# A change to a kernel

A Trainium2 kernel in raw Bass. Each change is traced through the code before it is run; then its result is given, and at the end why.

## The inputs

From the reference program:

~~~python
kernel_name = 'mk_metaformer_d2_conv_nhwc512_r4_b62b75'
~~~

The reference program's inputs, by name, type and shape:

~~~text
x: float32 [2, 16, 64, 128]
L0_conv_pos_bias: float32 [8, 64, 7]
L0_conv_W_qkv: float32 [128, 384]
L0_conv_W_out: float32 [128, 128]
L0_ffn_gate_w: float32 [8, 128]
L0_ffn_gate_b: float32 [8]
L0_ffn_sw1: float32 [2, 512, 128]
L0_ffn_sb1: float32 [2, 512]
L0_ffn_sw2: float32 [2, 128, 512]
L0_ffn_sb2: float32 [2, 128]
L0_ffn_rw1: float32 [8, 512, 128]
L0_ffn_rb1: float32 [8, 512]
L0_ffn_rw2: float32 [8, 128, 512]
L0_ffn_rb2: float32 [8, 128]
L1_conv_mask: float32 [1, 16, 1, 64, 64]
L1_conv_Wq: float32 [128, 128]
L1_conv_bq: float32 [128]
L1_conv_Wk: float32 [128, 128]
L1_conv_bk: float32 [128]
L1_conv_Wv: float32 [128, 128]
L1_conv_bv: float32 [128]
L1_conv_Wp: float32 [128, 128]
L1_conv_bp: float32 [128]
L1_conv_pos_bias: float32 [8, 64, 64]
L1_ffn_gate_w: float32 [8, 128]
L1_ffn_base_w1: float32 [8, 256, 128]
L1_ffn_spline_w1: float32 [8, 256, 128, 8]
L1_ffn_scaler_w1: float32 [8, 256, 128]
L1_ffn_base_w2: float32 [8, 256, 128]
L1_ffn_spline_w2: float32 [8, 256, 128, 8]
L1_ffn_scaler_w2: float32 [8, 256, 128]
L1_ffn_base_w3: float32 [8, 128, 256]
L1_ffn_spline_w3: float32 [8, 128, 256, 8]
L1_ffn_scaler_w3: float32 [8, 128, 256]
~~~

## The kernel

This version passes the check below. Parts that the changes do not touch are left out, as marked.

~~~python
from contextlib import ExitStack
import concourse.bass as bass
import numpy as np
from concourse import mybir
F32 = mybir.dt.float32
U32 = mybir.dt.uint32
F32R = mybir.dt.float32r
I32 = mybir.dt.int32
ACT = mybir.ActivationFunctionType
ALU = mybir.AluOpType
X = mybir.AxisListType.X
P = 128
TOKENS = 2048
TILES = TOKENS // P
GROUP = 4
TURNS = TILES // GROUP
HEADS = 8
DK = 16
PAIRS = HEADS // 2
BLK = 64
NEIGH = 3
FAR = -1.0e30
WINDOWS = 16
EXPERTS = 8
# ... lines 25 to 39 left out
SLOT_TILES = CHOICES * TOKENS // P + EXPERTS - 1
SPARE = P
PAIRED = CHOICES * TILES
KNOTS_PER_UNIT = 2.5
# ... lines 44 to 47 left out
C_ID = 0
C_HEAD = C_ID + P
C_HALF = C_HEAD + HEADS
C_UPPER = C_HALF + 2
# ... lines 52 to 58 left out
C_END = C_SPARE + 1
class Count:
    def __init__(self, sem, per_turn, credit=0):
        self.sem, self.per_turn, self.credit = sem, per_turn, credit
    def give_credit(self, eng):
        eng.sem_inc(self.sem, self.credit)
    def wait(self, eng, turn, n):
        eng.wait_ge(self.sem, turn * self.per_turn + (self.credit + n))
class TileCount:
    def __init__(self, sem, times=1, unroll=2, before=2):
        self.sem, self.times, self.unroll = sem, times, unroll
        self.credit = before * times
    def give_credit(self, eng):
        eng.sem_inc(self.sem, self.credit)
    def wait(self, eng, turn, n, part=None):
        done = self.times if part is None else part + 1
        eng.wait_ge(self.sem, turn * (self.unroll * self.times) + (n * self.times + done + self.credit))
class Chain:
    def __init__(self, eng, sem, turn=0, per_turn=0, done=0):
        self.eng, self.sem, self.turn, self.per_turn, self.done = eng, sem, turn, per_turn, done
    def after(self, ins):
        ins.then_inc(self.sem, 1)
        self.done += 1
        self.eng.wait_ge(self.sem, self.turn * self.per_turn + self.done if self.per_turn else self.done)
def layer_norm_stats(sb, sem, tag, x_sb, eps, stats=None, arrivals=None):
    taken = stats is not None
    if not taken:
        stats = sb(f"{tag}_stats", [P, TILES, 6])
    moments = sb(f"{tag}_moments", [P, TILES, 2])
    dev = sb(f"{tag}_dev", [P, TILES])
    rstd = sb(f"{tag}_rstd", [P, TILES])
    s_stats, s_mom, s_dev, s_rstd = (sem(f"{tag}_{n}") for n in ("s_stats", "s_mom", "s_dev", "s_rstd"))
    def vector(eng):
        if not taken:
            for t in range(TILES):
                if arrivals is not None and t % GROUP == 0:
                    eng.wait_ge(arrivals[t // GROUP], 16)
                eng.bn_stats(stats[:, t, :], x_sb[:, t, :]).then_inc(s_stats, 1)
        for t in range(TILES):
            if not taken:
                eng.wait_ge(s_stats, t + 1)
            eng.bn_aggr(moments[:, t, :], stats[:, t, :]).then_inc(s_mom, 1)
        eng.wait_ge(s_mom, TILES)
        eng.tensor_scalar(dev[:, :], moments[:, :, 1], eps, None, ALU.add).then_inc(s_mom, 1)
        eng.wait_ge(s_dev, 1)
        eng.reciprocal(rstd[:, :], dev[:, :]).then_inc(s_rstd, 1)
        eng.wait_ge(s_rstd, 1)
    def scalar(eng):
        eng.preload_act_table(ACT.Sqrt)
        eng.wait_ge(s_mom, TILES + 1)
        eng.activation(dev[:, :], dev[:, :], ACT.Sqrt).then_inc(s_dev, 1)
# ... lines 110 to 120 stand in the diff
            return own.enter_context(nc.sbuf_tensor(f"{tag}_{name}", shape, dt))
        def two(name, shape):
            return [sb(f"{name}{i}", shape) for i in range(2)]
        def ps(name, shape):
            return own.enter_context(nc.psum_tensor(f"{tag}_{name}", shape, F32))
# ... lines 126 to 422 stand in the diff
    level = sb(f"{tag}_level", shape)
    rank = sb(f"{tag}_rank", [P, TILES, EXPERTS])
    other = scores.unsqueeze(2).to_broadcast(shape)
    own = scores.unsqueeze(3).to_broadcast(shape)
    first = earlier.rearrange("p (a b) -> p a b", b=EXPERTS).unsqueeze(1).to_broadcast(shape)
    eng.tensor_tensor(above[:, :, :, :], other, own, ALU.is_gt)
    chain.after(eng.tensor_tensor(level[:, :, :, :], other, own, ALU.is_equal))
    chain.after(eng.tensor_tensor(level[:, :, :, :], level[:, :, :, :], first, ALU.mult))
    chain.after(eng.tensor_tensor(above[:, :, :, :], above[:, :, :, :], level[:, :, :, :], ALU.add))
    chain.after(eng.tensor_reduce(rank[:, :, :], above[:, :, :, :], X, ALU.add))
    return rank
def gelu_experts(nc, ctx, x_sb, consts, d, pool_work, to_clear, stats):
    ident = consts[:, C_ID:C_ID + P]
    with ExitStack() as own:
        def sb(name, shape, dt=F32):
            return own.enter_context(nc.sbuf_tensor(f"f0_{name}", shape, dt))
        def ps(name, shape):
            return own.enter_context(nc.psum_tensor(f"f0_{name}", shape, F32))
        def sem(name):
            return ctx.enter_context(nc.semaphore(f"f0_{name}"))
        ALL = EXPERTS + SHARED
        moments, rstd, stats_vector, stats_scalar = layer_norm_stats(sb, sem, "ln", x_sb, 1e-5, stats)
        xn = sb("xn", [P, TILES, P])
# ... lines 446 to 448 left out
        probs = sb("probs", [P, TILES, EXPERTS])
        top = sb("top", [P, TILES])
        mix = sb("mix", [P, TILES, ALL])
# ... lines 452 to 457 left out
        ps_up = [ps(f"ps_up{i}", [P, GROUP * P]) for i in range(4)]
        ps_dn = [ps(f"ps_dn{i}", [P, GROUP, P]) for i in range(2)]
        ps_free = [ps(f"ps_free{i}", [P, GROUP, P]) for i in range(2)]
# ... lines 461 to 464 left out
        STEPS = 2 * TURNS
# ... lines 466 to 469 left out
        normed = sem("normed")
        turned = sem("turned")
# ... lines 472 to 475 left out
        mixed = sem("mixed")
# ... lines 477 to 483 left out
        measured = sem("measured")
# ... lines 485 to 487 left out
        added = Count(sem("added"), STEPS * GROUP, credit=2 * GROUP)
        cols = Count(sem("cols"), 2)
# ... lines 490 to 492 left out
        with nc.Block() as block:
# ... lines 494 to 505 left out
            def _(eng):
# ... lines 507 to 509 left out
                for g in range(TURNS + 1):
                    if g >= 1:
                        eng.wait_ge(turned_out, g)
                    if g < TURNS:
                        for t in range(GROUP):
                            eng.wait_ge(normed, g * GROUP + t + 1)
                            mm = eng.transpose(ps_t[:, t, :], xn[:, g * GROUP + t, :], ident)
                        mm.then_inc(turned, 1)
                    if g >= 1:
                        for t in range((g - 1) * GROUP, g * GROUP):
                            mm = eng.matmul(ps_g[:, t, :], nT[:, t, :], gate[:, 0:EXPERTS], start=True, stop=True)
                mm.then_inc(gated, 1)
                def turn_mix(g):
                    eng.wait_ge(mixed, 1)
                    if g >= 1:
                        eng.wait_ge(mixT_out, g)
                    for t in range(GROUP):
                        mm = eng.transpose(ps_t[0:ALL, t, :], mix[:, g * GROUP + t, :], ident)
                    mm.then_inc(mixT_mm, 1)
                def output_biases(g):
# ... lines 530 to 532 left out
                    for t in range(GROUP):
                        mm = eng.matmul(ps_free[g % 2][:, t, :], mixT[:, g * GROUP + t, :], b2[:, :],
                                        start=True, stop=True)
                    mm.then_inc(b2_mm, 1)
                def go_up(i, s):
# ... lines 538 to 540 left out
                    for c in range(CH0):
                        acted.wait(eng, i, s * CH0 + c + 1 - 4)
                        for j, (wj, nj) in enumerate(PARTS):
                            mm = eng.matmul(ps_up[c][:, :], w_parts[a][wj][:, c * P:(c + 1) * P],
                                            n_parts[nj][:, g * GROUP:(g + 1) * GROUP, :],
                                            start=(j == 0), stop=(j == len(PARTS) - 1))
                        mm.then_inc(up.sem, 1)
                def go_down(i, s):
                    a, g = divmod(s, TURNS)
                    acted.wait(eng, i, (s + 1) * CH0)
                    added.wait(eng, i, (s - 1) * GROUP)
                    for t in range(GROUP):
                        for c in range(CH0):
                            mm = eng.matmul(ps_dn[s % 2][:, t, :], hid[s % 2][:, c, t * P:(t + 1) * P],
                                            wt[a][:, FF0 + c * P:FF0 + (c + 1) * P],
                                            start=(c == 0), stop=(c == CH0 - 1))
                    mm.then_inc(down.sem, 1)
# ... lines 558 to 573 left out
            def _(eng):
                down.give_credit(eng)
                stats_scalar(eng)
                for g in range(TURNS):
                    eng.wait_ge(turned, g + 1)
# ... lines 579 to 581 left out
                eng.activation(probs[:, :, :], probs[:, :, :], ACT.Exp).then_inc(s_exp, 1)
                eng.preload_act_table(ACT.Gelu)
                def pair_of_experts(i):
                    for s in range(STEPS):
                        a = s // TURNS
                        down.wait(eng, i, s - 1)
                        for c in range(CH0):
                            up.wait(eng, i, s * CH0 + c + 1)
                            eng.activation(hid[s % 2][:, c, :], ps_up[c][:, :], ACT.Gelu,
                                           bias=wt[a][:, 2 * FF0 + c:2 * FF0 + c + 1]).then_inc(acted.sem, 1)
# ... lines 592 to 604 left out
            def _(eng):
                stats_vector(eng)
                for t in range(TILES):
                    eng.tensor_scalar(xn[:, t, :], x_sb[:, t, :], moments[:, t, 0:1], rstd[:, t:t + 1],
                                      ALU.subtract, ALU.mult).then_inc(normed, 1)
# ... lines 610 to 654 left out
                def measure(s):
                    added.wait(eng, HALF - 1, (s + 1) * GROUP)
                    for t in range((s - TURNS) * GROUP, (s - TURNS + 1) * GROUP):
                        eng.bn_stats(stats[:, t, :], x_sb[:, t, :]).then_inc(measured, 1)
# ... lines 659 to 692 left out
    def work(eng):
        eng.dma_start(pos1[:, :, :], d["pos1"]).then_inc(s_tab, 16)
        eng.dma_start(mask1[:, :, :], d["mask1"]).then_inc(s_tab, 16)
        eng.wait_ge(s_tab, 32)
        shape = [P, PAIRS, 2, BLK]
        for n in range(WINDOWS // 2):
            eng.tensor_tensor(window_bias[:, n, :, :].rearrange("p (h b) k -> p h b k", b=2),
                              pos1[:, :, :].unsqueeze(2).to_broadcast(shape),
                              mask1[:, 2 * n:2 * n + 2, :].unsqueeze(1).to_broadcast(shape), ALU.add)\
               .then_inc(s_added, 1)
        with eng.Fori(0, EXPERTS // 2) as i:
            for a in range(2):
                at = bass.ds(2 * i + a, 1)
                eng.dma_start(raw[a][:, :], d["experts1"][at, :, :]).then_inc(loaded[a].sem, 16)
                eng.dma_start(scal[a][:, :], d["scalers1"][at, :, :]).then_inc(loaded[a].sem, 16)
            for a in range(2):
                loaded[a].wait(eng, i, 32)
                eng.sem_inc(gate, 1)
                first = raw[a][:, 0:BASES * 2 * FF1].rearrange("p (c o) -> p c o", c=BASES)
                eng.tensor_tensor(first, first, scal[a][:, 0:SCAL12].unsqueeze(1)
                                  .to_broadcast([P, BASES, 2 * FF1]), ALU.mult).then_inc(scaled.sem, 1)
                last = raw[a][:, W12:].rearrange("p (k c o) -> p k c o", k=CH1, c=FEAT)
                eng.tensor_tensor(last[:, :, 0:BASES, :], last[:, :, 0:BASES, :],
                                  scal[a][:, SCAL12:].rearrange("p (k o) -> p k o", k=CH1)
                                  .unsqueeze(2).to_broadcast([P, CH1, BASES, P]), ALU.mult)\
                   .then_inc(scaled.sem, 1)
                scaled.wait(eng, i, 2 * a + 1)
                eng.tensor_tensor(first[:, 0:FOLDS, :], first[:, 0:FOLDS, :], first[:, FOLDS:, :], ALU.subtract)\
                   .then_inc(prepared.sem, 1)
                scaled.wait(eng, i, 2 * a + 2)
                for k in range(CH1):
                    eng.tensor_tensor(last[:, k, 0:FOLDS, :], last[:, k, 0:FOLDS, :], last[:, k, FOLDS:BASES, :],
                                      ALU.subtract).then_inc(prepared.sem, 1)
                prepared.wait(eng, i, 3 * a + 3)
                rows = bass.ds((2 * i + a) * P, P)
                eng.dma_start(w12_dram[rows, :], raw[a][:, 0:W12]).then_inc(stored[a].sem, 16)
                eng.dma_start(w3_dram[rows, :], raw[a][:, W12:]).then_inc(stored[a].sem, 16)
            for a in range(2):
                stored[a].wait(eng, i, 32)
        eng.wait_ge(s_added, WINDOWS // 2)
# ... lines 733 to 736 left out
def route(nc, ctx, x_sb, consts, d, normed_dram, out, slots, lots, stats):
    ident = consts[:, C_ID:C_ID + P]
    with ExitStack() as own:
        def sb(name, shape, dt=F32):
            return own.enter_context(nc.sbuf_tensor(f"rt_{name}", shape, dt))
        def ps(name, shape):
            return own.enter_context(nc.psum_tensor(f"rt_{name}", shape, F32))
        def sem(name):
            return ctx.enter_context(nc.semaphore(f"rt_{name}"))
        moments, rstd, stats_vector, stats_scalar = layer_norm_stats(sb, sem, "ln", x_sb, 1e-5, stats)
        wide = [P, TILES, EXPERTS]
        xn = sb("xn", [P, TILES, P])
# ... lines 749 to 756 left out
        total = sb("total", wide)
# ... lines 758 to 760 left out
        before = sb("before", [P, EXPERTS, EXPERTS])
# ... lines 762 to 781 left out
        normed = sem("normed")
        turned = sem("turned")
# ... lines 784 to 935 left out
    def wait(self, eng, turn, n):
        eng.wait_ge(self.sems[n % 2], turn * 16 + (16 * (n // 2 + 1) + self.credit))
def spline_experts(nc, ctx, consts, ident, normed_dram, out, w12_dram, w3_dram, slots, lots):
    with ExitStack() as own:
        def sb(name, shape, dt=F32):
            return own.enter_context(nc.sbuf_tensor(f"kan_{name}", shape, dt))
        def ps(name, shape):
            return own.enter_context(nc.psum_tensor(f"kan_{name}", shape, F32))
        def sem(name):
            return ctx.enter_context(nc.semaphore(f"kan_{name}"))
# ... lines 946 to 948 left out
        def count(name, times=1):
# ... lines 950 to 977 left out
        px.turned = count("xturned")
        ps_x = [ps(f"ps_x{i}", [P, P]) for i in range(2)]
# ... lines 980 to 993 left out
        LAST = SLOT_TILES - 1
# ... lines 995 to 1009 left out
        with nc.Block() as block:
# ... lines 1011 to 1042 left out
                def step(turn, n):
                    fetch12(turn, n + 2)
                    if exists(turn, n - 2):
                        fetch3(turn, n)
# ... lines 1047 to 1051 left out
                def turn_x(turn, n):
                    if exists(turn, n):
                        in_x.wait(eng, turn, n)
                        px.copied.wait(eng, turn, n - 2)
                        eng.transpose(ps_x[n % 2][:, :], slot_x[n % 2][:, :], ident).then_inc(px.turned.sem, 1)
# ... lines 1057 to 1088 left out
                def step(turn, n):
                    layer3(turn, n - 2)
                    turn_x(turn, n + 3)
                    layers12(turn, n + 1)
# ... lines 1093 to 1096 left out
            def _(eng):
# ... lines 1098 to 1109 left out
                def distances(part, turn, n):
                    part.spread.wait(eng, turn, n)
                    t = part.t[n % 2][:, :, :]
                    eng.activation(t, t, ACT.Abs, bias=minus_reach).then_inc(part.dist.sem, 1)
                def squares(part, turn, n):
                    part.inside.wait(eng, turn, n)
                    part.summed.wait(eng, turn, n - 1)
# ... lines 1117 to 1124 left out
                def x_spread(turn, n):
                    if exists(turn, n):
                        px.turned.wait(eng, turn, n)
                        px.ready.wait(eng, turn, n - 2)
                        eng.activation(px.u[n % 2][:, :], ps_x[n % 2][:, :], ACT.Copy).then_inc(px.copied.sem, 1)
# ... lines 1130 to 1139 left out
                def half(turn, n):
                    px.used.wait(eng, turn, n)
                    ph.copied.wait(eng, turn, n - 1)
                    eng.activation(h1[:, :], ps_h[n % 2][:, 0:CH1, :], ACT.Copy).then_inc(h1_ok.sem, 1)
# ... lines 1144 to 1157 left out
                def step(turn, n):
                    half(turn, n)
                    x_squares(turn, n + 2)
                    x_silu(turn, n + 2)
                    x_spread(turn, n + 3)
                    x_distances(turn, n + 3)
                    store(turn, n - 2)
                    spread(ph, turn, n)
                    distances(ph, turn, n)
                    silu(ph, turn, n)
                    squares(ph, turn, n)
# ... lines 1169 to 1172 left out
            def _(eng):
# ... lines 1174 to 1179 left out
                def inside(part, turn, n):
                    part.dist.wait(eng, turn, n)
                    t = part.t[n % 2][:, :, :]
                    eng.tensor_scalar(t, t, REACH, REACH, ALU.min, ALU.subtract).then_inc(part.inside.sem, 1)
                def bases(part, turn, n):
# ... lines 1185 to 1187 left out
                    eng.scalar_tensor_tensor(near, t, 1.0, near, ALU.add, ALU.mult).then_inc(part.cubed.sem, 1)
                    part.used.wait(eng, turn, n - 2)
                    part.cubed.wait(eng, turn, n)
                    eng.scalar_tensor_tensor(part.f[n % 2][:, FOLDS:, :], near, 0.0, far, ALU.min, ALU.subtract)\
                       .then_inc(part.summed.sem, 1)
                    part.summed.wait(eng, turn, n)
                    for j in range(FOLDS):
                        ins = eng.scalar_tensor_tensor(part.f[n % 2][:, j, :], part.u[n % 2][:, :],
                                                       (FIRST_MIDDLE + j) / KNOTS_PER_UNIT,
                                                       part.f[n % 2][:, FOLDS + j, :], ALU.is_lt, ALU.mult)
                    ins.then_inc(part.ready.sem, 1)
# ... lines 1199 to 1217 left out
                def step(turn, n):
                    product(turn, n)
                    x_bases(turn, n + 2)
                    x_inside(turn, n + 3)
                    inside(ph, turn, n)
                    bases(ph, turn, n)
                tiles(eng, step)
            @block.gpsimd
            def _(eng):
                for c in (tokens_ok, slots_ok, out_y):
                    c.give_credit(eng)
                def gather_x(turn, n):
                    if exists(turn, n):
                        px.turned.wait(eng, turn, n - 2)
# ... lines 1232 to 1236 left out
                        eng.indirect_dma_start(out=slot_x[n % 2][:, :], out_offset=None, in_=normed_dram,
                                               in_offset=bass.IndirectOffsetOnAxis(ap=tokens_x[n % 2][:, 0:1], axis=0))\
                           .then_inc(in_x.of(n), 16)
                def slots_of(turn, n):
                    if exists(turn, n):
                        eng.tensor_copy(slots_y[n % 2][:, :].unsqueeze(1), slots[:, bass.ds(2 * turn + n, 1), :])\
# ... lines 1243 to 1247 left out
                def scatter_y(turn, n):
                    if exists(turn, n):
# ... lines 1250 to 1252 left out
                        eng.indirect_dma_start(
                            out=out, out_offset=bass.IndirectOffsetOnAxis(ap=slots_y[n % 2][:, 0:1], axis=0),
                            in_=y_sb[n % 2][:, :], in_offset=None, compute_op=ALU.add).then_inc(scattered.sem, 16)
                for n in range(4):
                    gather_x(0, n)
                def step(turn, n):
                    landed_y(turn, n - 3)
                    slots_of(turn, n - 1)
                    gather_x(turn, n + 4)
                    scatter_y(turn, n - 2)
                tiles(eng, step)
# ... lines 1264 to 1268 left out
def build(nc, d, out, stop=9):
    with ExitStack() as ctx:
        def sb(name, shape, dt=F32):
            return ctx.enter_context(nc.sbuf_tensor(name, shape, dt))
        def sem(name):
            return ctx.enter_context(nc.semaphore(name))
        x_sb = sb("x_sb", [P, TILES, P])
        consts = sb("consts", [P, C_END])
        ident = consts[:, C_ID:C_ID + P]
# ... lines 1278 to 1287 left out
        with ExitStack() as own:
            bias0 = own.enter_context(nc.sbuf_tensor("bias0", [P, HEADS, BLK], F32))
            pads0 = own.enter_context(nc.sbuf_tensor("pads0", [P, HEADS, 2 * NEIGH], F32))
            filled = sem("filled")
            def load0(eng):
                for g in range(TURNS):
                    at = slice(g * GROUP, (g + 1) * GROUP)
                    eng.dma_start(x_sb[:, at, :], d["x"].rearrange("(t p) c -> p t c", p=P)[:, at, :])\
                       .then_inc(s_x[g], 16)
                eng.dma_start(consts[:, :], d["consts"]).then_inc(s_c, 16)
                eng.dma_start(w0_sb[:, :], d["w0"]).then_inc(s_w0, 16)
                eng.dma_start(bias0[:, :, :], d["bias0"]).then_inc(s_w0, 16)
                eng.dma_start(pads0[:, :, :], d["pads0"]).then_inc(s_w0, 16)
            def arrived0(eng):
                eng.wait_ge(s_c, 16)
                eng.wait_ge(s_w0, 48)
            def fill0(eng, logits):
                for lg in logits:
# ... lines 1306 to 1312 stand in the diff
        w3_dram = nc.dram_tensor("w3_dram", (EXPERTS * P, W3), F32).ap()
        normed_dram = nc.dram_tensor("normed_dram", (TOKENS + SPARE, P), F32).ap()
        window_bias = sb("window_bias", [P, WINDOWS // 2, HEADS, BLK])
        slots = sb("slots", [P, SLOT_TILES, 2], U32)
        lots = sb("lots", [P, SLOT_TILES], U32)
        with ExitStack() as own:
            work = spline_weights(nc, lambda name, shape: own.enter_context(nc.sbuf_tensor(f"sw_{name}", shape, F32)),
                                  lambda name: sem(f"sw_{name}"), d, w12_dram, w3_dram, window_bias)
# ... lines 1321 to 1340 stand in the diff
def constants():
    c = np.zeros((P, C_END), np.float32)
    lane = np.arange(P)
    c[:, C_ID:C_ID + P] = np.eye(P)
    c[lane, C_HEAD + lane // DK] = DK ** -0.5
    c[lane, C_HALF + lane // DK % 2] = 1.0
    c[:, C_UPPER:C_UPPER + P] = lane[:, None] < lane[None, :]
    c[:, C_ONES:C_ONES + P] = 1.0
    e = np.arange(EXPERTS)
    c[:, C_EARLIER:C_TILE] = (e[None, :] < e[:, None]).reshape(1, -1)
# ... lines 1351 to 1356 left out
def layouts(i):
    a = {k: np.asarray(v) for k, v in i.items()}
    f = np.float32
    d = {"x": a["x"].reshape(TOKENS, P), "consts": constants()}
    wqkv = a["L0_conv_W_qkv"]
    d["w0"] = np.concatenate([wqkv, a["L0_conv_W_out"]], 1)
    keys = np.full((HEADS, BLK, BLK + 2 * NEIGH), FAR, f)
    for s in range(BLK):
        keys[:, s, s:s + 2 * NEIGH + 1] = a["L0_conv_pos_bias"][:, s, :]
    rows = keys.reshape(PAIRS, 2 * BLK, -1).transpose(1, 0, 2)
    rows = np.repeat(rows, 2, 1)
    d["bias0"] = rows[:, :, NEIGH:NEIGH + BLK]
    d["pads0"] = np.concatenate([rows[:, :, :NEIGH], rows[:, :, NEIGH + BLK:]], 2)
# ... lines 1370 to 1381 left out
    d["rows1"] = np.tile(np.concatenate([a["L1_conv_bv"], a["L1_conv_bp"]]), (P, 1))
    d["pos1"] = a["L1_conv_pos_bias"].reshape(PAIRS, P, BLK).transpose(1, 0, 2)
    mask = a["L1_conv_mask"].reshape(WINDOWS, BLK, BLK).transpose(1, 0, 2)
# ... lines 1385 to 1395 left out
def kernel(**inputs):
    import concourse.bacc as bacc
    from concourse.bass_utils import run_bass_kernel_spmd as run
# ... lines 1399 to 1404 left out
    r = run(nc, [{f"in_{n}": a for n, a in arrays.items()}], core_ids=[0])
    return r.results[0]["out"][:TOKENS].reshape(2, 16, 64, P)
~~~

## The check

Each version is built for the chip and then run in the instruction-level simulator with its race detector on. The run must end, and the outputs must be finite and agree with the reference within bounds. A version can fail by a data race, a semaphore race, a deadlock, NaN or inf, wrong values, a read of memory that it has not written, or a refusal by the build. The simulator fills memory that was never written with NaN and refuses most reads of bytes that still belong to an earlier tile.

## Change 1, to the kernel above

~~~diff
--- before.py
+++ after.py
@@ -110,11 +110,8 @@
     return moments, rstd, vector, scalar
 def attention(nc, sem, tag, x_sb, consts, load, arrived, keys, bias_of, fill, w, eps, next_stats,
               x_stats=None, x_arrivals=None):
-    LAG = 4
-    V_BUFFERS = LAG
+    V_BUFFERS = 4
     ident = consts[:, C_ID:C_ID + P]
-    head_scales = consts[:, C_HEAD:C_HEAD + HEADS]
-    half_of = [consts[:, C_HALF + i:C_HALF + i + 1] for i in range(2)]
     bq, bk, bv, bp = w.get("bq"), w.get("bk"), w.get("bv"), w.get("bp")
     with ExitStack() as own:
         def sb(name, shape, dt=F32):
@@ -126,297 +123,267 @@
         moments, rstd, stats_vector, stats_scalar = layer_norm_stats(sb, sem, "ln", x_sb, eps, x_stats, x_arrivals)
         xn = two("xn", [P, P])
         xnT = two("xnT", [P, P])
-        qT = two("qT", [P, P])
         kT = two("kT", [P, P])
-        v = [sb(f"v{i}", [P, P]) for i in range(V_BUFFERS)]
-        q_heads = two("q_heads", [P, 2, HEADS, BLK])
+        v = [sb(f"v{i}", [P, 2, P]) for i in range(V_BUFFERS)]
+        q_heads = two("q_heads", [P, 2, 2, BLK])
         logits = two("logits", [P, HEADS, keys])
         probs = two("probs", [P, HEADS, keys])
         weights = two("weights", [P, HEADS, BLK])
         probsT = two("probsT", [P, PAIRS, P])
-        top = two("top", [P, HEADS])
+        below = two("below", [P, HEADS])
         total = two("total", [P, HEADS])
         zT = two("zT", [P, P])
-        ps_x = ps("ps_x", [P, P])
-        ps_out = ps("ps_out", [P, 1, P])
+        q_scale = sb("q_scale", [P, 2])
+        q_bias = sb("q_bias", [P, 2])
+        ps_S = ps("ps_S", [P, PAIRS, GROUP, P])
+        ps_Z = ps("ps_Z", [P, 2, GROUP, P])
+        ps_P = ps("ps_P", [P, PAIRS, P])
         ps_qkv = ps("ps_qkv", [P, 3, P])
-        ps_S = [ps(f"ps_S{i}", [P, HEADS, BLK]) for i in range(2)]
-        ps_P = ps("ps_P", [P, PAIRS, P])
-        ps_Z = [ps(f"ps_Z{b}", [P, P]) for b in range(2)]
-        def tile_count(name):
-            return TileCount(sem(name), unroll=LAG, before=LAG)
-        normed = tile_count("normed")
-        turned = tile_count("turned")
-        xnT_ok = tile_count("xnT_ok")
-        proj = tile_count("proj")
-        q_ok = tile_count("q_ok")
-        k_ok = tile_count("k_ok")
-        v_copied = tile_count("v_copied")
-        v_ok = tile_count("v_ok") if bv is not None else v_copied
-        heads_ok = tile_count("heads_ok")
-        scored = tile_count("scored")
-        biased = tile_count("biased")
-        topped = tile_count("topped")
-        shifted = tile_count("shifted")
-        exped = tile_count("exped")
-        summed = tile_count("summed")
-        inv = tile_count("inv")
-        norm_p = tile_count("norm_p")
-        probs_turned = tile_count("probs_turned")
-        probsT_ok = tile_count("probsT_ok")
-        mixed = tile_count("mixed")
-        z_half = tile_count("z_half")
-        z_ok = tile_count("z_ok")
-        out_done = tile_count("out_done")
-        based = tile_count("based")
-        added = tile_count("added")
-        measured = TileCount(sem("measured"), unroll=LAG, before=0)
+        ps_x = ps_Z[:, 1, 1, :]
+        ps_out = ps_Z[:, 0, 1, :]
+        normed = sem("normed")
+        turned = sem("turned")
+        xnT_ok = sem("xnT_ok")
+        proj = sem("proj")
+        q_ready = sem("q_ready")
+        q_ok = sem("q_ok")
+        k_ok = sem("k_ok")
+        zeroed = sem("zeroed")
+        v_ok = sem("v_ok")
+        scored = sem("scored")
+        biased = sem("biased")
+        topped = sem("topped")
+        exped = sem("exped")
+        inv = sem("inv")
+        norm_p = sem("norm_p")
+        probs_turned = sem("probs_turned")
+        probsT_ok = sem("probsT_ok")
+        mixed = sem("mixed")
+        z_ok = sem("z_ok")
+        out_done = sem("out_done")
+        based = sem("based")
+        added = sem("added")
+        measured = sem("measured")
         gate = sem("gate")
-        assert TILES % LAG == 0
-        def steps(eng, step):
-            for n in range(LAG):
-                step(0, n)
-            with eng.Fori(0, TILES // LAG - 1) as i:
-                for n in range(LAG, 2 * LAG):
-                    step(i, n)
-            for n in range(LAG, 2 * LAG):
-                step(TILES // LAG - 1, n)
+        MIX = 5
+        LAST = 7
         def stage(work):
-            def run(turn, n):
-                if not isinstance(turn, int) or 0 <= LAG * turn + n < TILES:
-                    work(turn, n)
+            def run(n):
+                if 0 <= n < TILES:
+                    work(n)
             return run
-        def tile(turn, n):
-            return bass.ds(LAG * turn + n, 1)
+        def after(eng, count, n):
+            if n >= 0:
+                eng.wait_ge(count, n + 1)
         with nc.Block() as block:
             @block.sync
             def _(eng):
                 load(eng)
             @block.tensor
             def _(eng):
-                for c in (xnT_ok, q_ok, k_ok, v_copied, biased, probsT_ok, z_ok, added):
-                    c.give_credit(eng)
                 arrived(eng)
                 @stage
-                def turn_x(turn, n):
-                    normed.wait(eng, turn, n)
-                    xnT_ok.wait(eng, turn, n - 1)
-                    eng.transpose(ps_x[:, :], xn[n % 2][:, :], ident).then_inc(turned.sem, 1)
-                @stage
-                def project(turn, n):
-                    xnT_ok.wait(eng, turn, n)
-                    for c in (q_ok, k_ok, v_copied):
-                        c.wait(eng, turn, n - 1)
+                def turn_x(n):
+                    after(eng, normed, n)
+                    after(eng, z_ok, n - MIX)
+                    eng.transpose(ps_x, xn[n % 2][:, :], ident).then_inc(turned, 1)
+                @stage
+                def project(n):
+                    after(eng, xnT_ok, n)
+                    for c in (q_ok, k_ok, v_ok):
+                        after(eng, c, n - 1)
                     x, to = xnT[n % 2][:, :], ps_qkv
                     eng.matmul(to[:, 0, :], w["wq"], x, start=True, stop=True)
                     eng.matmul(to[:, 1, :], w["wk"], x, start=True, stop=True)
-                    eng.matmul(to[:, 2, :], x, w["wv"], start=True, stop=True).then_inc(proj.sem, 1)
-                @stage
-                def score(turn, n):
-                    heads_ok.wait(eng, turn, n)
-                    k_ok.wait(eng, turn, n)
-                    biased.wait(eng, turn, n - 2)
-                    for hp in range(PAIRS):
-                        for b in range(2):
-                            mm = eng.matmul(ps_S[n % 2][:, 2 * hp + b, :],
-                                            q_heads[n % 2][:, b, 2 * hp:2 * hp + 2, :],
-                                            kT[n % 2][:, b * BLK:(b + 1) * BLK], start=True, stop=True)
-                    mm.then_inc(scored.sem, 1)
-                @stage
-                def turn_probs(turn, n):
-                    norm_p.wait(eng, turn, n)
-                    probsT_ok.wait(eng, turn, n - 1)
+                    eng.matmul(to[:, 2, :], x, w["wv"], start=True, stop=True).then_inc(proj, 1)
+                @stage
+                def score(n):
+                    after(eng, q_ok, n)
+                    after(eng, k_ok, n)
+                    after(eng, biased, n - 1)
+                    for b in range(2):
+                        for hp in range(PAIRS):
+                            rows = slice(2 * DK * hp, 2 * DK * (hp + 1))
+                            mm = eng.matmul(ps_S[:, hp, 0, b * BLK:(b + 1) * BLK],
+                                            q_heads[n % 2][rows, b, :, :],
+                                            kT[n % 2][rows, b * BLK:(b + 1) * BLK], start=True, stop=True)
+                    mm.then_inc(scored, 1)
+                @stage
+                def turn_probs(n):
+                    after(eng, norm_p, n)
+                    after(eng, probsT_ok, n - 1)
                     for hp in range(PAIRS):
                         mm = eng.transpose(ps_P[:, hp, :], weights[n % 2][:, 2 * hp:2 * hp + 2, :], ident)
-                    mm.then_inc(probs_turned.sem, 1)
-                @stage
-                def mix(turn, n):
-                    probsT_ok.wait(eng, turn, n)
-                    v_ok.wait(eng, turn, n)
-                    z_ok.wait(eng, turn, n - 1)
+                    mm.then_inc(probs_turned, 1)
+                @stage
+                def mix(n):
+                    after(eng, probsT_ok, n)
+                    after(eng, v_ok, n)
+                    after(eng, added, n - 1)
+                    after(eng, xnT_ok, min(n + MIX - 1, TILES - 1))
                     eng.sem_inc(gate, 1)
                     for hp in range(PAIRS):
                         cols = slice(2 * DK * hp, 2 * DK * (hp + 1))
                         for b in range(2):
                             rows = slice(b * BLK, (b + 1) * BLK)
-                            mm = eng.matmul(ps_Z[b][cols, :], v[n % V_BUFFERS][rows, cols],
-                                            probsT[n % 2][rows, hp, :], start=True, stop=True)
-                    mm.then_inc(mixed.sem, 1)
-                @stage
-                def project_out(turn, n):
-                    z_ok.wait(eng, turn, n)
-                    added.wait(eng, turn, n - 1)
-                    eng.matmul(ps_out[:, 0, :], zT[n % 2][:, :], w["wo"], start=True, stop=True)\
-                       .then_inc(out_done.sem, 1)
-                def step(turn, n):
-                    project(turn, n - 1)
-                    mix(turn, n - 4)
-                    score(turn, n - 2)
-                    turn_x(turn, n)
-                    project_out(turn, n - 4)
-                    turn_probs(turn, n - 3)
-                steps(eng, step)
+                            for r in range(2):
+                                mm = eng.matmul(ps_Z[cols, b, 0, 0:BLK], v[n % V_BUFFERS][rows, r, cols],
+                                                probsT[n % 2][rows, hp, r * BLK:(r + 1) * BLK],
+                                                start=(r == 0), stop=(r == 1))
+                    mm.then_inc(mixed, 1)
+                @stage
+                def project_out(n):
+                    after(eng, z_ok, n)
+                    eng.matmul(ps_out, zT[n % 2][:, :], w["wo"], start=True, stop=True).then_inc(out_done, 1)
+                for i in range(TILES + LAST):
+                    score(i - 2)
+                    project(i - 1)
+                    mix(i - MIX)
+                    turn_probs(i - 4)
+                    turn_x(i)
+                    project_out(i - MIX)
             @block.scalar
             def _(eng):
-                for c in (turned, proj, heads_ok, scored, mixed, probs_turned, shifted):
-                    c.give_credit(eng)
                 stats_scalar(eng)
                 arrived(eng)
                 eng.preload_act_table(ACT.Exp)
-                @stage
-                def copy_x(turn, n):
-                    turned.wait(eng, turn, n)
-                    proj.wait(eng, turn, n - 2)
-                    eng.activation(xnT[n % 2][:, :], ps_x[:, :], ACT.Copy).then_inc(xnT_ok.sem, 1)
-                @stage
-                def copy_qkv(turn, n):
-                    proj.wait(eng, turn, n)
-                    heads_ok.wait(eng, turn, n - 2)
-                    if bq is not None:
-                        eng.activation(qT[n % 2][:, :], ps_qkv[:, 0, :], ACT.Identity, bias=bq)\
-                           .then_inc(q_ok.sem, 1)
+                eng.wait_ge(q_ready, 1)
+                @stage
+                def copy_x(n):
+                    after(eng, turned, n)
+                    after(eng, proj, n - 2)
+                    eng.activation(xnT[n % 2][:, :], ps_x, ACT.Copy).then_inc(xnT_ok, 1)
+                @stage
+                def scale_q(n):
+                    after(eng, proj, n)
+                    after(eng, scored, n - 2)
+                    for r in range(2):
+                        q = ps_qkv[:, 0, :].rearrange("p (b i) -> p b i", b=2)
+                        if bq is not None:
+                            ins = eng.activation(q_heads[n % 2][:, :, r, :], q, ACT.Identity, scale=q_scale[:, r:r + 1],
+                                                 bias=q_bias[:, r:r + 1])
+                        else:
+                            ins = eng.activation(q_heads[n % 2][:, :, r, :], q, ACT.Copy, scale=q_scale[:, r:r + 1])
+                    ins.then_inc(q_ok, 1)
+                @stage
+                def copy_k(n):
+                    after(eng, proj, n)
+                    after(eng, scored, n - 2)
+                    if bk is not None:
+                        eng.activation(kT[n % 2][:, :], ps_qkv[:, 1, :], ACT.Identity, bias=bk).then_inc(k_ok, 1)
                     else:
-                        eng.activation(qT[n % 2][:, :], ps_qkv[:, 0, :], ACT.Copy).then_inc(q_ok.sem, 1)
-                    scored.wait(eng, turn, n - 2)
-                    if bk is not None:
-                        eng.activation(kT[n % 2][:, :], ps_qkv[:, 1, :], ACT.Identity, bias=bk)\
-                           .then_inc(k_ok.sem, 1)
-                    else:
-                        eng.activation(kT[n % 2][:, :], ps_qkv[:, 1, :], ACT.Copy).then_inc(k_ok.sem, 1)
-                    mixed.wait(eng, turn, n - V_BUFFERS)
-                    eng.activation(v[n % V_BUFFERS][:, :], ps_qkv[:, 2, :], ACT.Copy).then_inc(v_copied.sem, 1)
-                @stage
-                def exponentials(turn, n):
-                    shifted.wait(eng, turn, n)
-                    eng.activation(probs[n % 2][:, :, :], probs[n % 2][:, :, :], ACT.Exp).then_inc(exped.sem, 1)
-                @stage
-                def copy_probs(turn, n):
-                    probs_turned.wait(eng, turn, n)
-                    mixed.wait(eng, turn, n - 2)
-                    eng.activation(probsT[n % 2][:, :, :], ps_P[:, :, :], ACT.Copy).then_inc(probsT_ok.sem, 1)
-                def step(turn, n):
-                    copy_qkv(turn, n - 1)
-                    copy_x(turn, n)
-                    copy_probs(turn, n - 3)
-                    exponentials(turn, n - 2)
-                steps(eng, step)
+                        eng.activation(kT[n % 2][:, :], ps_qkv[:, 1, :], ACT.Copy).then_inc(k_ok, 1)
+                @stage
+                def copy_v(n):
+                    if n == 0:
+                        eng.wait_ge(zeroed, V_BUFFERS)
+                    after(eng, proj, n)
+                    after(eng, mixed, n - V_BUFFERS)
+                    for r in range(2):
+                        heads = "p (h r c) -> p h r c"
+                        ins = eng.activation(v[n % V_BUFFERS][:, r, :].rearrange(heads, r=2, c=DK)[:, :, r, :],
+                                             ps_qkv[:, 2, :].rearrange(heads, r=2, c=DK)[:, :, r, :], ACT.Copy)
+                    ins.then_inc(v_ok, 1)
+                @stage
+                def exponentials(n):
+                    after(eng, topped, n)
+                    after(eng, norm_p, n - 2)
+                    for h in range(HEADS):
+                        ins = eng.activation(probs[n % 2][:, h, :], logits[n % 2][:, h, :], ACT.Exp,
+                                             bias=below[n % 2][:, h:h + 1], accum_out=total[n % 2][:, h:h + 1])
+                    ins.then_inc(exped, 1)
+                @stage
+                def copy_probs(n):
+                    after(eng, probs_turned, n)
+                    after(eng, mixed, n - 2)
+                    eng.activation(probsT[n % 2][:, :, :], ps_P[:, :, :], ACT.Copy).then_inc(probsT_ok, 1)
+                for i in range(TILES + LAST):
+                    copy_k(i - 2)
+                    scale_q(i - 2)
+                    copy_v(i - 2)
+                    copy_x(i - 1)
+                    copy_probs(i - 5)
+                    exponentials(i - 3)
             @block.gpsimd
             def _(eng):
-                if bv is not None:
-                    v_ok.give_credit(eng)
+                for b in range(V_BUFFERS):
+                    eng.memset(v[b][:, :, :], 0.0).then_inc(zeroed, 1)
                 arrived(eng)
                 @stage
-                def spread_heads(turn, n):
-                    q_ok.wait(eng, turn, n)
-                    scored.wait(eng, turn, n - 2)
-                    shape = [P, 2, HEADS, BLK]
-                    eng.tensor_tensor(q_heads[n % 2][:, :, :, :],
-                                      qT[n % 2][:, :].rearrange("p (b i) -> p b i", b=2).unsqueeze(2).to_broadcast(shape),
-                                      head_scales.unsqueeze(1).unsqueeze(3).to_broadcast(shape), ALU.mult)\
-                       .then_inc(heads_ok.sem, 1)
-                @stage
-                def normalise(turn, n):
-                    inv.wait(eng, turn, n)
-                    probs_turned.wait(eng, turn, n - 2)
+                def normalise(n):
+                    after(eng, inv, n)
+                    after(eng, probs_turned, n - 2)
                     eng.tensor_tensor(weights[n % 2][:, :, :], probs[n % 2][:, :, 0:BLK],
                                       total[n % 2][:, :].unsqueeze(2).to_broadcast([P, HEADS, BLK]), ALU.mult)\
-                       .then_inc(norm_p.sem, 1)
-                @stage
-                def add_bv(turn, n):
-                    v_copied.wait(eng, turn, n)
-                    eng.tensor_tensor(v[n % V_BUFFERS][:, :], v[n % V_BUFFERS][:, :], bv, ALU.add).then_inc(v_ok.sem, 1)
-                @stage
-                def add_bp(turn, n):
-                    normed.wait(eng, turn, n)
+                       .then_inc(norm_p, 1)
+                @stage
+                def add_bp(n):
+                    after(eng, normed, n)
                     eng.sem_inc(gate, 1)
-                    eng.tensor_tensor(x_sb[:, tile(turn, n), :], x_sb[:, tile(turn, n), :], bp.unsqueeze(1), ALU.add)\
-                       .then_inc(based.sem, 1)
-                def step(turn, n):
-                    normalise(turn, n - 3)
-                    spread_heads(turn, n - 1)
-                    if bv is not None:
-                        add_bv(turn, n - 1)
+                    eng.tensor_tensor(x_sb[:, n, :], x_sb[:, n, :], bp, ALU.add).then_inc(based, 1)
+                for i in range(TILES + LAST):
                     if bp is not None:
-                        add_bp(turn, n)
-                steps(eng, step)
+                        add_bp(i)
+                    normalise(i - 5)
             @block.vector
             def _(eng):
-                for c in (normed, topped, summed, exped, inv, norm_p, out_done, z_half, based):
-                    c.give_credit(eng)
                 stats_vector(eng)
                 arrived(eng)
                 fill(eng, logits)
-                @stage
-                def norm(turn, n):
-                    turned.wait(eng, turn, n - 2)
-                    at = tile(turn, n)
-                    eng.tensor_scalar(xn[n % 2][:, :], x_sb[:, at, :], moments[:, at, 0], rstd[:, at],
-                                      ALU.subtract, ALU.mult).then_inc(normed.sem, 1)
-                @stage
-                def add_bias(turn, n):
-                    scored.wait(eng, turn, n)
-                    shifted.wait(eng, turn, n - 2)
-                    eng.tensor_tensor(logits[n % 2][:, :, 0:BLK], ps_S[n % 2][:, :, :], bias_of(turn, n), ALU.add)\
-                       .then_inc(biased.sem, 1)
-                @stage
-                def shift(turn, n):
-                    biased.wait(eng, turn, n)
-                    eng.tensor_reduce(top[n % 2][:, :], logits[n % 2][:, :, :], X, ALU.max).then_inc(topped.sem, 1)
-                    topped.wait(eng, turn, n)
-                    norm_p.wait(eng, turn, n - 2)
-                    eng.tensor_tensor(probs[n % 2][:, :, :], logits[n % 2][:, :, :],
-                                      top[n % 2][:, :].unsqueeze(2).to_broadcast([P, HEADS, keys]), ALU.subtract)\
-                       .then_inc(shifted.sem, 1)
-                @stage
-                def row_sums(turn, n):
-                    exped.wait(eng, turn, n)
-                    eng.tensor_reduce(total[n % 2][:, :], probs[n % 2][:, :, :], X, ALU.add).then_inc(summed.sem, 1)
-                @stage
-                def invert_sums(turn, n):
-                    summed.wait(eng, turn, n)
-                    eng.reciprocal(total[n % 2][:, :], total[n % 2][:, :]).then_inc(inv.sem, 1)
-                def z_block(n, b):
-                    return zT[n % 2][:, b * BLK:(b + 1) * BLK]
-                @stage
-                def first_heads(turn, n):
-                    mixed.wait(eng, turn, n)
-                    out_done.wait(eng, turn, n - 2)
-                    for b in range(2):
-                        ins = eng.tensor_scalar(z_block(n, b), ps_Z[b][:, 0:BLK], half_of[0], None, ALU.mult)
-                    ins.then_inc(z_half.sem, 1)
-                @stage
-                def second_heads(turn, n):
-                    z_half.wait(eng, turn, n)
-                    for b in range(2):
-                        ins = eng.scalar_tensor_tensor(z_block(n, b), ps_Z[b][:, BLK:], half_of[1], z_block(n, b),
-                                                       ALU.mult, ALU.add)
-                    ins.then_inc(z_ok.sem, 1)
-                @stage
-                def add_out(turn, n):
-                    out_done.wait(eng, turn, n)
+                half = consts[:, C_HALF:C_HALF + 2]
+                if bq is not None:
+                    eng.tensor_scalar(q_bias[:, :], half, bq, DK ** -0.5, ALU.mult, ALU.mult)
+                eng.tensor_scalar(q_scale[:, :], half, DK ** -0.5, None, ALU.mult).then_inc(q_ready, 1)
+                @stage
+                def norm(n):
+                    after(eng, turned, n - 2)
+                    eng.tensor_scalar(xn[n % 2][:, :], x_sb[:, n, :], moments[:, n, 0:1], rstd[:, n:n + 1],
+                                      ALU.subtract, ALU.mult).then_inc(normed, 1)
+                @stage
+                def add_bias(n):
+                    after(eng, scored, n)
+                    after(eng, exped, n - 2)
+                    eng.tensor_tensor(logits[n % 2][:, :, 0:BLK].rearrange("p (h b) k -> p h b k", b=2),
+                                      ps_S[:, :, 0, :].rearrange("p h (b k) -> p h b k", b=2),
+                                      bias_of(n).rearrange("p (h b) k -> p h b k", b=2), ALU.add).then_inc(biased, 1)
+                @stage
+                def take_max(n):
+                    after(eng, biased, n)
+                    eng.tensor_reduce(below[n % 2][:, :], logits[n % 2][:, :, :], X, ALU.max, negate=True)\
+                       .then_inc(topped, 1)
+                @stage
+                def invert_sums(n):
+                    after(eng, exped, n)
+                    eng.reciprocal(total[n % 2][:, :], total[n % 2][:, :]).then_inc(inv, 1)
+                @stage
+                def take_z(n):
+                    after(eng, mixed, n)
+                    after(eng, out_done, n - 2)
+                    z = zT[n % 2][:, :].rearrange("p (b i) -> p b i", b=2)
+                    if bv is not None:
+                        eng.tensor_scalar(z, ps_Z[:, :, 0, 0:BLK], bv, None, ALU.add).then_inc(z_ok, 1)
+                    else:
+                        eng.tensor_copy(z, ps_Z[:, :, 0, 0:BLK]).then_inc(z_ok, 1)
+                @stage
+                def add_out(n):
+                    after(eng, out_done, n)
                     if bp is not None:
-                        based.wait(eng, turn, n)
-                    at = tile(turn, n)
-                    eng.tensor_tensor(x_sb[:, at, :], x_sb[:, at, :], ps_out[:, :, :], ALU.add)\
-                       .then_inc(added.sem, 1)
-                @stage
-                def measure(turn, n):
-                    added.wait(eng, turn, n)
+                        after(eng, based, n)
+                    eng.tensor_tensor(x_sb[:, n, :], x_sb[:, n, :], ps_out, ALU.add).then_inc(added, 1)
+                @stage
+                def measure(n):
+                    after(eng, added, n)
                     eng.sem_inc(gate, 1)
-                    at = tile(turn, n)
-                    eng.bn_stats(next_stats[:, at, :], x_sb[:, at, :]).then_inc(measured.sem, 1)
-                def step(turn, n):
-                    norm(turn, n)
-                    row_sums(turn, n - 3)
-                    first_heads(turn, n - 4)
-                    invert_sums(turn, n - 3)
-                    second_heads(turn, n - 4)
-                    add_bias(turn, n - 2)
-                    add_out(turn, n - 4)
-                    shift(turn, n - 2)
-                    measure(turn, n - 4)
-                steps(eng, step)
-                measured.wait(eng, TILES // LAG - 1, LAG - 1)
+                    eng.bn_stats(next_stats[:, n, :], x_sb[:, n, :]).then_inc(measured, 1)
+                for i in range(TILES + LAST):
+                    norm(i)
+                    measure(i - 7)
+                    add_bias(i - 3)
+                    take_z(i - 6)
+                    take_max(i - 3)
+                    invert_sums(i - 4)
+                    add_out(i - 6)
+                eng.wait_ge(measured, TILES)
 def rank_experts(eng, chain, sb, scores, earlier, tag):
     shape = [P, TILES, EXPERTS, EXPERTS]
     above = sb(f"{tag}_above", shape)
@@ -1306,7 +1273,7 @@
                     eng.tensor_copy(lg[:, :, BLK:BLK + 2 * NEIGH], pads0[:, :, :]).then_inc(filled, 1)
                 eng.wait_ge(filled, 2)
             attention(nc, attention_sem, "a0", x_sb, consts, load0, arrived0, BLK + 2 * NEIGH,
-                      lambda turn, n: bias0[:, :, :], fill0,
+                      lambda n: bias0[:, :, :], fill0,
                       {n: w0_sb[:, i * P:(i + 1) * P] for i, n in enumerate(("wq", "wk", "wv", "wo"))}, 1e-6, stats,
                       x_arrivals=s_x)
         w12_dram = nc.dram_tensor("w12_dram", (EXPERTS * P, W12), F32).ap()
@@ -1321,20 +1288,22 @@
             gelu_experts(nc, ctx, x_sb, consts, d, work, attention_sems.values(), stats)
         with ExitStack() as own:
             w1_sb = own.enter_context(nc.sbuf_tensor("w1_sb", [P, 4 * P + 2], F32))
-            rows1 = own.enter_context(nc.sbuf_tensor("rows1", [P, 2 * P], F32))
+            bp_row = own.enter_context(nc.sbuf_tensor("bp_row", [P, P], F32))
+            bv_col = own.enter_context(nc.sbuf_tensor("bv_col", [P, 1], F32))
             s_w1 = sem("s_w1")
             def load1(eng):
                 eng.dma_start(w1_sb[:, :], d["w1"]).then_inc(s_w1, 16)
-                eng.dma_start(rows1[:, :], d["rows1"]).then_inc(s_w1, 16)
+                eng.dma_start(bp_row[:, :], d["rows1"][:, P:]).then_inc(s_w1, 16)
+                eng.dma_start(bv_col[:, :], d["rows1"][0:1, 0:P].rearrange("o p -> p o")).then_inc(s_w1, 16)
             def arrived1(eng):
-                eng.wait_ge(s_w1, 32)
+                eng.wait_ge(s_w1, 48)
             def fill1(eng, logits):
                 pass
             w = {n: w1_sb[:, i * P:(i + 1) * P] for i, n in enumerate(("wq", "wk", "wv", "wo"))}
             w |= {"bq": w1_sb[:, 4 * P:4 * P + 1], "bk": w1_sb[:, 4 * P + 1:4 * P + 2],
-                  "bv": rows1[:, 0:P], "bp": rows1[:, P:]}
+                  "bv": bv_col[:, :], "bp": bp_row[:, :]}
             attention(nc, attention_sem, "a1", x_sb, consts, load1, arrived1, BLK,
-                      lambda turn, n: window_bias[:, bass.ds((turn * GROUP + n) % (WINDOWS // 2), 1), :, :],
+                      lambda n: window_bias[:, n % (WINDOWS // 2), :, :],
                       fill1, w, 1e-6, stats, stats)
         route(nc, ctx, x_sb, consts, d, normed_dram, out, slots, lots, stats)
         spline_experts(nc, ctx, consts, ident, normed_dram, out, w12_dram, w3_dram, slots, lots)
~~~

### Trace

1. The hunks, in order.
 - Constants: `LAG`, `head_scales` and `half_of` go, and `V_BUFFERS = 4` stays.
 - Buffers: `qT` goes, `q_heads` shrinks to [P,2,2,64], and `v` becomes [P,2,P]. `top` becomes `below`; `q_scale` and `q_bias` are new.
 - PSUM: `ps_S` is one [P,4,4,128] tensor and `ps_Z` is [P,2,4,128]. `ps_x` and `ps_out` become slices of `ps_Z`.
 - Semaphores: credited counts become plain counts with `after`, and the loops become 23 static trips.
 - PE: row-tiled `score`, zero-padded two-step `mix`, reordered stages.
 - ACT: masked Q scaling, split V copy, eight Exp activations with `accum_out`.
 - Pool: `memset` of `v`; `spread_heads` and `add_bv` go.
 - DVE: negated maximum, `take_z`, `add_out`, `measure`.
 - Callers: one-argument bias lambdas, `bp_row`, `bv_col`, `s_w1` at 48.

2. Does PSUM fit? `ps_S` is 4·4·128·4 = 8192 bytes, `ps_Z` 4096, `ps_P` 2048 and `ps_qkv` 1536. The sum is 15872 of 16384 bytes. In allocation order the banks are S 0-3, Z 4-5, P 6 and qkv 7, with no matmul output straddling a bank. In SBUF `q_heads` falls from 8192 to 2048 bytes per partition, `qT` returns 1024, and `v` adds 2048. The large terms shrink.

3. Is the masked Q right? `q_scale[:, r]` is 0.25 where `(lane // 16) % 2 == r`, otherwise 0. `q_bias` is half·bq·0.25, so ACT gives (q+bq)·0.25·mask. For pair hp, K is partitions 32hp to 32hp+31, M is (r, i) = 128 and N is 64 keys. The result at partition r·64+i, column (hp, b·64+k), is head 2hp+r in block b. That matches the old `2 * hp + b` slot, and `add_bias` maps "(h b)" the same way. Only `q_scale` increments `q_ready`, but the Trainium skill's PSUM page calls the VectorE queue strict FIFO, and `q_bias` precedes it there.

4. Are the score matmuls legal as row tiles? They start at 0/32/64/96, the positions the TensorE page gives. The PSUM page quotes that different row tiles are not able to access the same PSUM bank at the same time. Tile hp always writes bank hp, for both b; `ps_S[:, hp, 0, ...]` closes it. In `mix`, row tiles 0 and 64 write Z banks 4 and 5 respectively.

5. Can `start=True` damage an accumulation? For each hp and b, r=0 and r=1 are adjacent on PE and target one bank and quadrant hp. No other start on that bank and quadrant intervenes. Later `turn_x` and `project_out` clear bits only and write columns 128 to 255, so Z columns 0 to 63 keep their data.

6. Is mix numerically the same? `probsT` rows are b·64+k and columns r·64+i. `v[:, r, :]` holds channels of parity r, with zeros elsewhere. The sum over r therefore puts each head on its own channels, replacing the half masks. The zeros come from four memsets; `copy_v(0)` waits `zeroed` ≥ 4 and writes only parity slices, so later reuse keeps them. Adding bv after mixing equals adding it to V because weights sum to 1 over 64 keys in layer 1; layer 0 has no bv in `w`.

7. Bank 5 is shared by Z b=1 and `ps_x`. Question: can PE, ACT and DVE meet there?
 - `turn_x(n)` waits `z_ok` for n-5.
 - `mix(n)` waits `xnT_ok` for n+4.
 At trip 8, `mix(3)` waits for `copy_x(7)`, `turn_x(8)` waits for `take_z(3)`, and `copy_x(8)` waits for `turn_x(8)`. At trip 9 `mix(4)` waits for `copy_x(8)`. At trips 1 to 4 no `z_ok` wait exists, but `project(i-1)` waits `xnT_ok` ≥ i before `turn_x(i)`, so `ps_x` is free. In the tail `min(..., TILES - 1)` makes the wait 16, which is reachable. It closes.

8. Bank 4 holds Z b=0 and `ps_out`. `project_out(n)` waits `z_ok` n, so `take_z` has read. `mix(n)` waits `added` n-1, so `add_out` has read. ACT never touches this bank.

9. Remaining PSUM banks. `score(n)` waits `biased` n-1 before overwriting single-buffered `ps_S`. `project(n)` waits q, k and v copies of n-1. `turn_probs(n)` waits `probsT_ok` n-1. Every reader waits on the producing matmul's count.

10. Can the reordered stages deadlock? PE trip i needs:
 - ACT trip i for q, k, v, `xnT_ok` and `probsT_ok(i-5)`;
 - DVE trip i for `biased(i-3)` and `added(i-6)`.
 Those rest on PE trip i-1 or older. Forward-looking waits: `turn_probs(i-4)` needs Pool trip i+1, which needs `inv(i-4)` from DVE trip i and `normed(i+1)`, itself needing `turned(i-1)`. `turn_x(i)` needs `take_z(i-5)` in DVE trip i+1. Before it, `add_bias(i-2)` needs `scored(i-2)`, already issued in PE trip i, and `exped(i-4)` from ACT trip i-1. `mixed(i-5)` also precedes `turn_x(i)`. With i=8: `take_z(3)` needs `score(6)`, `exped(4)` and `mix(3)`, all earlier. No cycle. Trip 22 runs `measure(15)`, reaching 16.

11. SBUF reuse.
 - `xn` waits `turned`, `xnT` waits `proj`, and `kT` and `q_heads` wait `scored`, each n-2.
 - `v` waits `mixed` n-4, `probsT` waits `mixed` n-2, `weights` waits `probs_turned` n-2, and `zT` waits `out_done` n-2.
 - `probs` and `total` wait `norm_p` n-2, which follows the reciprocal.
 - `below(n)` is rewritten without its own wait. `add_bias(n)` earlier on DVE waited `exped` n-2, after the last bias read; that closes it.
 - `logits(n)` has the same wait.

12. Is the new softmax complete? The total covers all `keys`, 70 in layer 0, including pads filled before `topped`. Each head has its own accumulator column. Only the eighth activation increments, and ACT is strict FIFO. Pad logits of -1e30 go to zero as before.

13. Layer 1 loads three DMAs at 16 and waits for all 48, so no partial count matters. `bv_col` takes 128 single elements, one per partition; slow, but inside `rows1`. `n % 8` equals the old window index. Whether the builder objects to this column load, to a pointer scale with Copy, or to `negate` is something the Trainium skill does not say. The semaphore cache and its clearing lines are left out; the new names go through the same `attention_sem`.

14. Nothing found amounts to a fault. The riskiest new access is `turn_x` writing bank 5 beside `take_z`; `after(eng, z_ok, n - MIX)` closes it, with `after(eng, xnT_ok, min(n + MIX - 1, TILES - 1))` guarding the reverse direction. The remaining risk is a builder rule on a new operand form. The forecast is a pass.

Verdict before the run: it passes the check (chance of passing: 83 in 100).

### Result

The version passed the check. It also gave the right result on a Trainium2 chip.

## Why change 1 passed

A near version failed with a data race:

~~~text
PsumBankConflict: PSUM bank conflict (core 0): PE WRITE(a0_ps_S) and the earlier DVE READ(a0_ps_S) both use PSUM bank 0, partitions 0-31, and nothing orders them: the earlier instruction is DVE instruction #41 and engine PE is only synchronized with DVE instructions through #40.
Prior Instruction I-1406 : DVE TensorTensor wait:S[att_scored]>=1 out=[dt.float32@a0_logits0_set:[[560, 128], [70, 8], [1, 64]]] in=[dt.float32@a0_ps_S_set:[[2048, 128], [512, 4], [1, 128]], dt.float32@bias0_set:[[512, 128], [1, 512]]] op=AluOpType.add  update:S[att_biased]++1
[cut]
~~~

From that version to this one (the hunks that bear on the fault; 9 others are left out):

~~~diff
--- before.py
+++ after.py
@@ -136,10 +136,10 @@
         q_scale = sb("q_scale", [P, 2])
         q_bias = sb("q_bias", [P, 2])
-        ps_S = ps("ps_S", [P, PAIRS, 2, 2 * P])
+        ps_S = ps("ps_S", [P, PAIRS, GROUP, P])
         ps_Z = ps("ps_Z", [P, 2, GROUP, P])
         ps_P = ps("ps_P", [P, PAIRS, P])
         ps_qkv = ps("ps_qkv", [P, 3, P])
-        ps_x = ps_Z[:, 0, 2, :]
-        ps_out = ps_Z[:, 1, 2, :]
+        ps_x = ps_Z[:, 1, 1, :]
+        ps_out = ps_Z[:, 0, 1, :]
         normed = sem("normed")
         turned = sem("turned")
@@ -200,9 +201,9 @@
                     after(eng, q_ok, n)
                     after(eng, k_ok, n)
-                    after(eng, biased, n - 2)
+                    after(eng, biased, n - 1)
                     for b in range(2):
                         for hp in range(PAIRS):
                             rows = slice(2 * DK * hp, 2 * DK * (hp + 1))
-                            mm = eng.matmul(ps_S[:, hp, n % 2, b * BLK:(b + 1) * BLK],
+                            mm = eng.matmul(ps_S[:, hp, 0, b * BLK:(b + 1) * BLK],
                                             q_heads[n % 2][rows, b, :, :],
                                             kT[n % 2][rows, b * BLK:(b + 1) * BLK], start=True, stop=True)
@@ -344,5 +345,5 @@
                     after(eng, exped, n - 2)
                     eng.tensor_tensor(logits[n % 2][:, :, 0:BLK].rearrange("p (h b) k -> p h b k", b=2),
-                                      ps_S[:, :, n % 2, 0:P].rearrange("p h (b k) -> p h b k", b=2),
+                                      ps_S[:, :, 0, :].rearrange("p h (b k) -> p h b k", b=2),
                                       bias_of(n).rearrange("p (h b) k -> p h b k", b=2), ALU.add).then_inc(biased, 1)
                 @stage
~~~

`score` writes four row tiles, each into its own bank through `ps_S[:, hp, 0, ...]`. `add_bias` reads all four banks with one DVE instruction. The easy break is PE starting tile n+1 in those banks while DVE still reads tile n. The line `after(eng, biased, n - 1)` stops that.

The near version shows what the line prevents. Its `ps_S` was `[P, PAIRS, 2, 2 * P]`, so one 2048-byte bank per pair held both slots `n % 2`, and `score` waited only `after(eng, biased, n - 2)`. The slots had different addresses but the same bank. The message names the earlier DVE read I-1406, waiting `S[att_scored]>=1`, which is `add_bias(0)` on bank 0, partitions 0-31. PE was synchronized only through DVE #40, and the read is #41. The PE write is likely `score(1)`, for which `biased, n - 2` gives no wait.

The deciding rule is in the PSUM page and the message alike: order two engines by bank and quadrant, not by address.

This version also puts `ps_x` and `ps_out` in `ps_Z` banks. There the waits on `z_ok`, `added` and `xnT_ok` order PE, ACT and DVE.

The trace in hindsight. The forecast was right. Step 9 decided it: `score(n)` waits `biased` n-1 before `ps_S` is overwritten. Steps 7 and 8 closed the `ps_Z` sharing. Recounted: PSUM 8192+4096+2048+1536 = 15872 bytes, and `turn_x(8)` waits for `take_z(3)`. Step 14 ranked the bank 5 pair as riskiest, while the near run broke on the `ps_S` pair that step 9 had closed in one sentence. The result settles step 13's doubts about the column load, the pointer scale with Copy and `negate`. Step 13 also rested on the left-out lines that cache and clear the `att_` semaphores.

To carry over. When two buffers of a PSUM tensor are packed into one bank and share a quadrant, a wait sized for two buffers (n - 2) no longer by itself separates PE's write from another engine's read. Recheck each such wait by bank and quadrant, and where both are shared see that PE's write of n is ordered after the other engine's read of n - 1.
